# A change to a kernel

A Trainium2 kernel in raw Bass. Each change is traced through the code before it is run; then its result is given, and at the end why.

## The inputs

From the reference program:

~~~python
kernel_name = 'mk_adaln_d2_jaxref_r8_079e14'
~~~

The reference program's inputs, by name, type and shape:

~~~text
L0_attn_x: float32 [16, 512, 128]
L0_attn_A: float32 [128, 16, 16]
L0_attn_Bp: float32 [128, 16]
L0_attn_Cp: float32 [128, 16]
L0_attn_Dp: float32 [128]
L0_attn_Wg: float32 [128, 128]
L0_attn_bg: float32 [128]
L0_attn_gamma: float32 [128]
L0_attn_beta: float32 [128]
L0_ffn_gate_w: float32 [128, 8]
L0_ffn_gate_b: float32 [8]
L0_ffn_expert_w: float32 [8, 128, 128]
L0_ffn_expert_b: float32 [8, 128]
L0_c: float32 [16, 128]
L0_wmod: float32 [128, 768]
L1_attn_Wq: float32 [128, 128]
L1_attn_bq: float32 [128]
L1_attn_Wk: float32 [128, 128]
L1_attn_bk: float32 [128]
L1_attn_Wv: float32 [128, 128]
L1_attn_bv: float32 [128]
L1_attn_Wo: float32 [128, 128]
L1_attn_bo: float32 [128]
L1_ffn_norm_scale: float32 [128]
L1_ffn_gate_w: float32 [128, 8]
L1_ffn_gate_b: float32 [8]
L1_ffn_mlp1_w: float32 [8, 128, 512]
L1_ffn_mlp1_b: float32 [8, 512]
L1_ffn_mlp2_w: float32 [8, 256, 128]
L1_ffn_mlp2_b: float32 [8, 128]
L1_c: float32 [16, 128]
L1_wmod: float32 [128, 768]
~~~

## The kernel

This version passes the check below. Parts that the changes do not touch are left out, as marked.

~~~python
from contextlib import ExitStack
import concourse.bass as bass
from concourse import mybir
from concourse.alu_op_type import AluOpType as ALU
F32 = mybir.dt.float32
BF16 = mybir.dt.bfloat16
I32 = mybir.dt.int32
U32 = mybir.dt.uint32
ACT = mybir.ActivationFunctionType
AX = mybir.AxisListType
P = 128
D = 128
C = 4
N = 16
R = 8
G = D // R
H = 16
HD = D // H
E = 8
I2 = 512
U = 4
EPS = 1e-5
LEVELS = 7
NOWHERE = 1e6
CON = {}
# ... lines 26 to 29 left out
def build(nc, a, out):
    B = a["x"].shape[0]
    NI = B // U
    TILES = B * C
    rows_dram = nc.dram_tensor("rows_dram", [B, len(ROWS) * D], F32).ap()
    taps_dram = nc.dram_tensor("taps_dram", [D, 2 * P], F32)
    ctx = ExitStack()
    names_used = []
    with ctx:
        def sb(name, shape, dt=F32, scope=ctx):
            names_used.append(name)
            return scope.enter_context(nc.sbuf_tensor(f"{name}_{len(names_used)}", shape, dt))
        phase_sems = []
        passed = nc.alloc_semaphore(name="passed")
        def sem(name):
            phase_sems.append(nc.alloc_semaphore(name=name))
            return phase_sems[-1]
        def hold(eng, semaphore, value, i=None):
# ... lines 48 to 56 left out
        ps = ctx.enter_context(nc.psum_tensor("ps", [P, 8, 512], F32))
        con = sb("con", [P, CON_W])
        def k(name, parts=P):
            at, width = CON[name]
            return con[0:parts, at:at + width]
# ... lines 62 to 64 left out
        x_tok = sb("x_tok", [P, TILES, D])
# ... lines 66 to 69 left out
        states_of = sb("states_of", [P, G, 3, P], scope=ssm)
        TO_STATE, CARRY, TO_OUT = range(3)
        toep = [sb(f"toep{u}", [P, R, P], scope=ssm) for u in range(U)]
# ... lines 73 to 84 stand in the diff
            a_in = sb("a_in", [P, 2, G, N], scope=sc)
            a1t = sb("a1t", [P, G, Q], scope=sc)
            odd = sb("odd", [P, QR], scope=sc)
# ... lines 88 to 94 stand in the diff
            wmod = sb("wmod", [P, 2, 6 * D], scope=sc)
            vecs = sb("vecs", [B, 2, D], scope=sc)
# ... lines 97 to 100 left out
            NT1 = U * C
            st = sb("st", [P, TILES, 6], scope=sc)
            mv = sb("mv", [P, TILES, 2], scope=sc)
            rstd = sb("rstd", [P, TILES], scope=sc)
            shift = sb("shift", [P, TILES], scope=sc)
            nrm = [sb(f"nrm{j}", [P, C, D], scope=sc) for j in range(NB)]
            h_t = [sb(f"h_t{u}", [P, C * P], scope=sc) for u in range(U)]
            wmod_room = wmod[:, :, :].rearrange("p l d -> p (l d)")
            sig = [wmod_room[:, u * C * P:(u + 1) * C * P] for u in range(3)] + [sb("sig3", [P, C * P], scope=sc)[:, :]]
            s_x = [sem(f"s_x{j}") for j in range(NI)]
            s_con = sem("s_con")
            s_zero = sem("s_zero")
            s_a = sem("s_a")
            s_c = sem("s_c")
            s_wm = sem("s_wm")
            s_par = sem("s_par")
            s_bc = sem("s_bc")
            s_odd = sem("s_odd")
# ... lines 119 to 125 left out
            s_seed = sem("s_seed")
            s_sqt = sem("s_sqt")
            s_sqtc = sem("s_sqtc")
            s_a1 = sem("s_a1")
            s_cbd = sem("s_cbd")
            s_sqc = sem("s_sqc")
# ... lines 132 to 136 left out
            s_tout = sem("s_tout")
            s_t0 = sem("s_first_toep")
            s_st = sem("p1_stats")
            s_mv = sem("p1_mean_var")
            s_ve = sem("p1_var_eps")
# ... lines 142 to 148 stand in the diff
            s_gs = sem("p1_gate")
# ... lines 150 to 160 stand in the diff
                def _(sp):
                    sp.dma_start(con[:, :], a["con"]).then_inc(s_con, 16)
                    with nc.allow_non_contiguous_dma(reason="small state matrices"):
                        sp.dma_start(a_in[:, 0, :, :], a["A"].rearrange("r n g m -> (r n) g m")).then_inc(s_a, 16)
                    sp.dma_start(ccol[:, :], a["C_col"]).then_inc(s_bc, 16)
# ... lines 166 to 193 stand in the diff
                    sp.wait_ge(s_t0, U * 16)
                @block.gpsimd
                def _(pool):
                    nc.gpsimd.memset(cbd[:, :, :], 0.0).then_inc(s_zero, 1)
                    nc.gpsimd.memset(dcol[:, :], 0.0).then_inc(s_zero, 1)
                    nc.gpsimd.memset(taps[:, :, 0:P], 0.0).then_inc(s_zero, 1)
                    nc.gpsimd.memset(states_of[:, :, CARRY, :], 0.0).then_inc(s_zero, 1)
                    def roots(i):
                        ts = slice(i * NT1, (i + 1) * NT1)
                        pool.wait_ge(s_mv, i + 1)
# ... lines 204 to 229 stand in the diff
                        for t in range(seen[0], seen[0] + many):
                            last = nc.vector.bn_aggr(mv[:, t, :], st[:, t, :])
# ... lines 232 to 237 stand in the diff
                                                sig[b % U].rearrange("p (c t) -> p c t", c=C), ALU.mult).then_inc(s_xr, 1)
                    def put(b):
                        dve.wait_ge(s_xt, b + 1)
                        dst = xg[:, :, b * C:(b + 1) * C]
                        nc.vector.tensor_copy(dst.rearrange("p d c -> p c d"), ps[:, BACK1 + b % 2, :].rearrange("p (c d) -> p c d", c=C)).then_inc(s_w, 1)
                    gates = [(ga0[:, :], sign[0:B, 0:D]), (rowv[:, 4, :], sign[0:B, D:2 * D]),
                             (mod_t[:, GB0, :], sign[:, 2 * D:2 * D + B]), (mod_t[:, GA1, :], sign[:, 2 * D + B:2 * D + 2 * B])]
# ... lines 245 to 251 stand in the diff
                            return
                        dve.wait_ge(s_dv, n)
# ... lines 254 to 271 left out
                    nc.vector.tensor_reduce(odd[:, :], k("group_of").rearrange("p (j q) -> p q j", q=QR), AX.X, ALU.add).then_inc(s_odd, 1)
                    dve.wait_ge(s_odd, 1)
                    dve.wait_ge(s_bc, 2 * 16)
# ... lines 275 to 291 stand in the diff
                            if lv < LEVELS - 1:
                                nc.vector.tensor_copy(power_t[:, gs, m:2 * m + Q], squared(q, 1)[:, :, 0:m + Q]).then_inc(s_sqtc, 1)
# ... lines 294 to 318 stand in the diff
                        if b < B:
                            keep(b)
                        if b == 0:
                            dve.wait_ge(s_fin, 1)
                            nc.vector.tensor_copy(taps[:, :, P:2 * P], ps[:, FIN, :].rearrange("p (g m) -> p g m", m=P)).then_inc(s_tapc, 1)
# ... lines 324 to 329 stand in the diff
                def _(act):
                    with nc.allow_non_contiguous_dma(reason="small state matrices"):
                        act.dma_start(a_in[:, 1, :, :], a["A_t"].rearrange("r n g m -> (r n) g m")).then_inc(s_a, 16)
                    act.wait_ge(s_c, 16)
                    nc.scalar.activation(sg_t[:, :, :], c_t[:, :, :], ACT.Sigmoid).then_inc(s_sig, 1)
                    def modulation():
                        act.wait_ge(s_modT, 1)
                        for j in range(8):
                            last = nc.scalar.activation(mod_t[:, j, :], ps[:, 6, 16 * j:16 * j + B], ACT.Copy,
# ... lines 339 to 341 left out
                        nc.scalar.activation(ga0[:, :], ps[0:B, 7, 0:D], ACT.Copy)
# ... lines 343 to 360 stand in the diff
                                nc.scalar.activation(power[:, gs, m:2 * m + Q], squared(q, 0)[:, :, 0:m + Q], ACT.Copy).then_inc(s_sqc, 1)
# ... lines 362 to 372 stand in the diff
                            act.wait_ge(s_xr, b - U + 1)
# ... lines 374 to 431 stand in the diff
                            last = nc.tensor.transpose(ps[:, TURN + b % 2, c * P:(c + 1) * P], nrm[b % NB][:, c, :], ident)
                        last.then_inc(s_nt, 1)
                    def gate(b):
# ... lines 435 to 437 left out
                        nc.tensor.matmul(ps[:, GATE + b % 2, :], wg[:, :], h_t[b % U][:, :], start=True, stop=True).then_inc(s_gm, 1)
                    def back(b):
# ... lines 440 to 442 left out
                        for c in range(C):
                            last = nc.tensor.transpose(ps[:, BACK1 + b % 2, c * P:(c + 1) * P], nrm[b % NB][:, c, :], ident)
                        last.then_inc(s_xt, 1)
                    def final(n):
                        bank = FIN + n % 2
# ... lines 448 to 473 stand in the diff
                    for b in range(B + 1):
                        if b + 1 < B:
                            turned(b + 1)
                        if b < B:
# ... lines 478 to 487 stand in the diff
            carry = [sb(f"carry{u}", [P, R, TS], scope=sc) for u in range(U)]
            s_toep = [sem(f"p2_toep{u}") for u in range(U)]
# ... lines 490 to 502 left out
            class Group:
# ... lines 504 to 516 left out
                def channels(self, v, first=0, many=R):
                    at = (self.i * U + v) * R + first
# ... lines 519 to 616 left out
        with ExitStack() as sc:
# ... lines 618 to 625 left out
            which = sb("which", [K3, 2], scope=sc)
# ... lines 627 to 677 left out
                    def load(w):
                        src = rows_dram[w:w + 1, 0:2 * D]
                        sp.dma_start(rows[w % W][:, :, :], src.rearrange("o (j d) -> (o j) d", d=D).partition_broadcast(P)).then_inc(s_rows[w % W], 16)
# ... lines 681 to 830 left out
                    def statistics(w):
                        for c in range(C):
                            last = nc.vector.bn_stats(halves[:, c, :], features_of(w * C + c))
                        last.then_inc(s["y_sum"], 1)
                        done(dve, "y_sum", w)
                        for c in range(C):
                            last = nc.vector.bn_aggr(moments[:, w * C + c, :], halves[:, c, :])
                        last.then_inc(s["y_sq"], 1)
                        done(dve, "y_sq", w)
# ... lines 840 to 1000 left out
        VE = HD + 1
        PAY = D + 4
        S = 2
        SP = S * P
# ... lines 1005 to 1022 left out
        first = sb("first", [P, E])
# ... lines 1024 to 1035 left out
        with ExitStack() as sc:
# ... lines 1037 to 1052 left out
            which = sb("which", [3, 2], scope=sc)
# ... lines 1054 to 1058 left out
            mv = [sb(f"mv{j}", [P, C, 2], scope=sc) for j in range(2)]
# ... lines 1060 to 1066 left out
            qk = [sb(f"qk{j}", [P, 2, C * P], scope=sc) for j in range(2)]
            ex = sb("ex", [P, 2, C * P], scope=sc)
            lg = sb("lg", [P, 2, C * P], scope=sc)
            v1 = [sb(f"v1{j}", [P, C, VE, H], scope=sc) for j in range(2)]
# ... lines 1071 to 1074 left out
            skv = [sb(f"skv{j}", [P, C - 1, VE, H], scope=sc) for j in range(2)]
# ... lines 1076 to 1113 left out
            NUM = 4
            Q_PS, K_PS, V_PS = 5, 6, 7
            DEN, X_TURN, STATE = 5, 5, 5
            WO, SPREAD, PAY_TURN, RANK = 6, 6, 6, 6
            BACK, K1, LOGIT = 7, 7, 7
            GROUPS = P // (2 * H)
# ... lines 1120 to 1130 left out
            gs = [nrm0[v][:, :, :].rearrange("p c d -> p (c d)").rearrange("p (f t) -> p f t", f=2) for v in range(2)]
# ... lines 1132 to 1135 left out
            Q = 8
# ... lines 1137 to 1150 left out
            class Tiles:
# ... lines 1152 to 1170 left out
                def at(self, v, many=1):
# ... lines 1172 to 1174 left out
                def packed(self, ahead=0):
                    i = self.i + ahead
                    at = slice(i, i + 1) if isinstance(i, int) else bass.ds(i, 1)
# ... lines 1178 to 1191 left out
            def tile(w, c):
                return x_tok[:, w * C + c, :]
            def seq(w):
                return x_tok[:, w * C:(w + 1) * C, :]
            def of_tile(ap, w, c):
                return ap[:, w * C + c:w * C + c + 1]
# ... lines 1198 to 1204 stand in the diff
                    sp.dma_start(bkf[:, :], a["bqkv"][D:QK].partition_broadcast(3)).then_inc(s["first"], 16)
                    sp.dma_start(wqkv[:, :], a["Wqkv_t"]).then_inc(s["first"], 16)
                    sp.dma_start(b2f, a["b2"].rearrange("e d -> (e d)").partition_broadcast(3)).then_inc(m["bias"], 16)
                    with nc.allow_non_contiguous_dma(reason="one number per partition"):
                        sp.dma_start(bq[:, :], a["bqkv"][0:D].rearrange("(p o) -> p o", o=1)).then_inc(s["first"], 16)
                        by_slot = a["bqkv"][QK:3 * D].rearrange("(h e) -> h e", e=HD)
                        for e in range(HD):
                            sp.dma_start(bv[e * H:(e + 1) * H, :], by_slot[:, e:e + 1]).then_inc(s["slots"], 16)
                        sp.dma_start(ns[:, :], a["ns"].rearrange("(p o) -> p o", o=1)).then_inc(s["weights"], 16)
                    wo_by_slot = a["Wo_t"].rearrange("(h e) d -> h e d", e=HD)
                    for e in range(HD):
                        sp.dma_start(wo[e * H:(e + 1) * H, :], wo_by_slot[:, e, :]).then_inc(s["slots"], 16)
# ... lines 1217 to 1219 left out
                    def load(w):
                        sp.dma_start(rows[w % W][:, :, :], rows_dram[w:w + 1, 2 * D:5 * D].rearrange("o (j d) -> (o j) d", d=D).partition_broadcast(P)).then_inc(
                            s_rows[w % W], 16)
# ... lines 1223 to 1247 left out
                    def body(t, steps):
                        for v in steps:
                            at = t.row(v)
# ... lines 1251 to 1270 left out
                def _(pool):
# ... lines 1272 to 1274 left out
                    nc.gpsimd.tensor_copy(low_heads[:, 0:H], k("head_of"))
                    nc.gpsimd.tensor_copy(high_heads[:, H:2 * H], k("head_of"))
                    for c in range(C):
                        at = 2 * H * (c - 1) if c else H
# ... lines 1279 to 1289 left out
                    def send(w, i):
                        if exists(w):
# ... lines 1292 to 1295 left out
                            t, slot = i // 2, i % 2
# ... lines 1297 to 1326 left out
                def _(act):
# ... lines 1328 to 1442 left out
                    def feat(w):
                        if exists(w):
# ... lines 1445 to 1448 left out
                            nc.scalar.activation(f_t[w % 2][:, :], ps[:, X_TURN, :], ACT.Identity, bias=mod_t[:, SA1, w:w + 1],
                                                 scale=mod_t[:, CA1, w:w + 1]).then_inc(s["feat"], 1)
# ... lines 1451 to 1521 left out
                    def body(t, steps):
                        first = isinstance(t.i, int) and t.i == 0
# ... lines 1524 to 1551 left out
                def _(dve):
# ... lines 1553 to 1572 left out
                    for j in range(2):
# ... lines 1574 to 1577 left out
                        nc.vector.tensor_tensor(b2f[:, :], b2f[:, :], b2r[:, :], ALU.subtract).then_inc(m["split"], 1)
# ... lines 1579 to 1587 left out
                    nc.vector.tensor_copy(earlier[:, :], k("before"))
                    nc.vector.memset(eps[:, :], EPS)
                    nc.vector.memset(restart[:, :, 0:1], 0.0)
                    nc.vector.memset(restart[:, :, 1:C + 1], 1.0)
# ... lines 1592 to 1598 stand in the diff
                        need(dve, "fold", 1)
                        nc.vector.scalar_tensor_tensor(mod_t[:, GA_BO, :], mod_t[:, GA1, :], bvo[:, :], mod_t[:, GA_BO, :], ALU.mult, ALU.add).then_inc(s["folded"], 1)
                    def divided(w):
                        if exists(w):
# ... lines 1603 to 1605 left out
                            nc.vector.tensor_tensor(g_t[:, :], ps[:, NUM, :], rb[:, :], ALU.mult).then_inc(s["att"], 1)
                    def weighted(w, c):
                        if exists(w):
                            g = w * C + c
                            need(dve, "tri", g + 1)
                            need(dve, "qk", w + 1)
                            need(dve, "red", g - 1)
                            q_in = qk[w % 2][:, 0, c * P:(c + 1) * P].unsqueeze(1).to_broadcast([P, HD, P])
# ... lines 1614 to 1623 left out
                    def corrected(w):
                        if exists(w):
# ... lines 1626 to 1628 left out
                            nc.vector.tensor_tensor(qk[w % 2][:, :, :], qk[w % 2][:, :, :], ex[:, :, :], ALU.subtract).then_inc(s["sub"], 1)
                    def softplus(w):
                        if exists(w):
                            need(dve, "sub", w + 1)
                            need(dve, "ln", w + 1)
                            nc.vector.tensor_tensor(qk[w % 2][:, :, :], qk[w % 2][:, :, :], lg[:, :, :], ALU.add).then_inc(s["qk"], 1)
                    def first_cum(w):
                        if exists(w):
                            need(dve, "k1", w + 1)
                            need(dve, "den", w)
                            nc.vector.tensor_tensor(qd[:, :], ps[:, K1, :], qk[w % 2][:, 0, :], ALU.mult).then_inc(s["qd"], 1)
                    def states(w):
                        if exists(w):
                            if w == 0:
                                folded()
# ... lines 1644 to 1651 stand in the diff
                            for c in range(1, C - 1):
                                need(dve, "skv", (C - 2) * w + c - 1)
                                nc.vector.tensor_tensor(skv[w % 2][:, c, :, :], skv[w % 2][:, c, :, :], skv[w % 2][:, c - 1, :, :], ALU.add).then_inc(s["skv"], 1)
# ... lines 1655 to 1854 left out
                    def body(t, steps):
                        for v in steps:
                            if t.exists(v):
                                bank = 2 + 2 * (v % 2)
# ... lines 1859 to 1889 left out
                def _(pe):
# ... lines 1891 to 1936 left out
                    def sums(w, c):
                        if exists(w):
# ... lines 1939 to 1941 left out
                            for e in range(HD):
                                last = nc.tensor.matmul(cum(g)[:, e, :], kv[g % KB][:, e, :], k("upto"), start=True, stop=True)
                            last.then_inc(s["tri"], 1)
                    def reduced(w, c):
                        if exists(w):
                            g = w * C + c
                            if c == 0:
                                need(pe, "folded", 1)
# ... lines 1950 to 1959 stand in the diff
                                    last = nc.tensor.matmul(ps[2 * H * j:2 * H * (j + 1), NUM, c * P:(c + 1) * P], chosen_heads[:, :], qc[g % 2][:, 2 * j + half, :],
                                                            start=(c == 0 and half == 0), stop=(half == 1))
                            last.then_inc(s["red"], 1)
                    def turned(w):
                        if exists(w):
# ... lines 1965 to 1968 left out
                            need(pe, "ds", issued["states"])
# ... lines 1970 to 2055 left out
                    def states(w):
                        if exists(w):
                            if w == 0:
                                pe.wait_ge(s["weights"], 3 * 16)
                                pe.wait_ge(s["slots"], 2 * HD * 16)
                                pe.wait_ge(s["heads"], 1)
                                pe.wait_ge(s["init"], 3)
                                nc.tensor.matmul(ps[:, NUM, 0:1], wo[:, :], bv[:, :], start=True, stop=True).then_inc(s["fold_ps"], 1)
                            need(pe, "abs_q", issued["queries"])
                            need(pe, "relu_q", issued["queries"])
                            need(pe, "rden", issued["denominators"])
                            need(pe, "feat", issued["turned"])
                            need(pe, "ds", issued["states"])
                            issued["states"] += 1
# ... lines 2070 to 2079 stand in the diff
                            if w == 0:
                                pe.wait_ge(s["init"], 3)
# ... lines 2082 to 2117 left out
                    for n in range(B + 6):
                        logits_back(n - 6)
                        turned(n)
# ... lines 2121 to 2129 stand in the diff
                        first_cum(n - 1)
# ... lines 2131 to 2156 left out
                    def body(t, steps):
                        packed = before = None
                        for v in steps:
# ... lines 2160 to 2162 left out
                            if t.exists(v):
                                bank = 2 + 2 * (v % 2)
# ... lines 2165 to 2191 left out
def constants():
    import numpy as np
    q = np.arange(P)
    parts = dict(
        ident=np.eye(P),
        upto=q[:, None] <= q[None],
        before=q[:, None] < q[None],
        ones=np.ones((P, P)),
        group_of=q[:, None] // N == np.arange(R)[None],
        head_of=q[:, None] // HD == np.arange(H)[None],
# ... lines 2202 to 2244 left out
~~~

## The check

Each version is built for the chip and then run in the instruction-level simulator with its race detector on. The run must end, and the outputs must be finite and agree with the reference within bounds. A version can fail by a data race, a semaphore race, a deadlock, NaN or inf, wrong values, a read of memory that it has not written, or a refusal by the build. The simulator fills memory that was never written with NaN and refuses most reads of bytes that still belong to an earlier tile.

## Change 1, to the kernel above

~~~diff
--- before.py
+++ after.py
@@ -73,12 +73,14 @@
         wg = sb("wg", [P, D], scope=ssm)
         bg = sb("bg", [P, 1], scope=ssm)
         with ExitStack() as sc:
-            QR = 2
+            QR = 4
             Q = QR * N
-            QUADS = P // Q
-            GQ = G // QUADS
+            HALVES = P // Q
+            FOURS = 4
+            GQ = G // FOURS
+            TQ = P // FOURS
             NB = 8
-            SLOTS = QUADS * LEVELS
+            SLOTS = FOURS * LEVELS
             power = sb("power", [P, G, P + Q], scope=sc)
             power_t = sb("power_t", [P, G, P + Q], scope=sc)
             wout, vin = power[:, :, 0:P], power_t[:, :, 0:P]
@@ -88,7 +90,7 @@
             bcol = sb("bcol", [P, G], scope=sc)
             ccol = sb("ccol", [P, G], scope=sc)
             dcol = sb("dcol", [P, GQ], scope=sc)
-            cbd = sb("cbd", [P, G, Q], scope=sc)
+            cbd = sb("cbd", [P, G, TQ], scope=sc)
             taps = sb("taps", [P, GQ, 2 * P], scope=sc)
             c_t = sb("c_t", [P, 2, B], scope=sc)
             sg_t = sb("sg_t", [P, 2, B], scope=sc)
@@ -142,7 +144,7 @@
             s_rs = sem("p1_rstd")
             s_sh = sem("p1_shift")
             s_n = sem("p1_normed")
-            s_np = sem("p1_normed_pool")
+            s_nd = sem("p1_normed_dve")
             s_nt = sem("p1_transposed")
             s_h = sem("p1_modulated")
             s_gm = sem("p1_gate_product")
@@ -150,11 +152,12 @@
             s_xr = sem("p1_gated")
             s_xt = sem("p1_back")
             s_w = sem("p1_written")
-            BY_ACT = 2
             TURN, GATE, BACK1, FIN = 0, 2, 4, 6
+            EARLY = 3
+            by_act = [C] * EARLY + [1 if b < 12 else 2 for b in range(EARLY, B)]
             def squared(q, which):
                 return ps[:, 2 * q + which, :].rearrange("p (g n) -> p g n", g=GQ)
-            def of_quad(j):
+            def of_half(j):
                 return slice(j * Q, (j + 1) * Q)
             with nc.Block() as block:
                 @block.sync
@@ -166,28 +169,28 @@
                     sp.dma_start(bcol[:, :], a["B_col"]).then_inc(s_bc, 16)
                     sp.dma_start(c_t[:, :, :], a["c_t"]).then_inc(s_c, 16)
                     sp.dma_start(wmod[:, :, :], a["wmod"]).then_inc(s_wm, 16)
-                    def load(j):
-                        h0 = slice(j * U, (j + 1) * U)
-                        sp.dma_start(x_tok[:, j * NT1:(j + 1) * NT1, :], a["x"][h0].rearrange("b (c p) d -> p (b c) d", p=P)).then_inc(s_x[j], 16)
-                    load(0)
+                    def load(b):
+                        sp.dma_start(x_tok[:, b * C:(b + 1) * C, :], a["x"][b].rearrange("(c p) d -> p c d", p=P)).then_inc(s_x[b // U], 16)
+                    for b in range(U):
+                        load(b)
                     sp.dma_start(wg[:, :], a["Wg_t"]).then_inc(s_par, 16)
                     sp.dma_start(bg[:, :], a["bg"]).then_inc(s_par, 16)
                     sp.dma_start(bo[:, :], a["bo"]).then_inc(s_par, 16)
                     for j, name in enumerate(("gamma", "beta")):
                         sp.dma_start(vecs[:, j, :], a[name].partition_broadcast(B)).then_inc(s_par, 16)
-                    load(1)
                     sp.wait_ge(s_zero, 2)
                     with nc.allow_non_contiguous_dma(reason="one number per channel"):
-                        for j in range(QUADS):
-                            sp.dma_start(dcol[j * Q:j * Q + R, :], a["D_col"].rearrange("r (g j) -> j r g", j=QUADS)[j]).then_inc(s_par, 16)
-                    for j in range(2, NI):
-                        load(j)
+                        for j in range(FOURS):
+                            sp.dma_start(dcol[j * TQ:j * TQ + R, :], a["D_col"].rearrange("r (g j) -> j r g", j=FOURS)[j]).then_inc(s_par, 16)
+                    for b in range(U, B):
+                        sp.wait_ge(s_sqt, 2 * (b - U) + 2)
+                        load(b)
                     sp.wait_ge(s_rows, 1)
                     sp.dma_start(rows_dram, rowv[:, :, :].rearrange("b j d -> b (j d)")).then_inc(s_rout, 16)
                     sp.wait_ge(s_tap, 1)
-                    for j in range(QUADS):
-                        sp.dma_start(taps_dram.ap().rearrange("(g j r) t -> j r g t", j=QUADS, r=R)[j], taps[j * Q:j * Q + R, :, :]).then_inc(s_tout, 16)
-                    sp.wait_ge(s_tout, QUADS * 16)
+                    for j in range(FOURS):
+                        sp.dma_start(taps_dram.ap().rearrange("(g j r) t -> j r g t", j=FOURS, r=R)[j], taps[j * TQ:j * TQ + R, :, :]).then_inc(s_tout, 16)
+                    sp.wait_ge(s_tout, FOURS * 16)
                     for u in range(U):
                         sp.dma_start(toep[u][:, :, :], bass.AP(taps_dram, u * (R * 2 * P) + 1, [[1, P], [2 * P, R], [1, P]])).then_inc(s_t0, 16)
                     sp.wait_ge(s_rout, 16)
@@ -204,26 +207,16 @@
                         nc.gpsimd.tensor_scalar(rstd[:, ts], mv[:, ts, 1], EPS, None, ALU.add).then_inc(s_ve, 1)
                         pool.wait_ge(s_ve, i + 1)
                         nc.gpsimd.tensor_tensor(rstd[:, ts], rstd[:, ts], k("minus_half"), ALU.pow).then_inc(s_rs, 1)
-                        pool.wait_ge(s_rs, i + 1)
-                    def norm(b):
-                        if b >= NB:
-                            pool.wait_ge(s_xt, b - NB + 1)
-                        for c in range(C):
-                            t = b * C + c
-                            last = nc.gpsimd.tensor_scalar(nrm[b % NB][:, c, :], x_tok[:, t, :], mv[:, t, 0:1], rstd[:, t:t + 1], ALU.subtract, ALU.mult)
-                        last.then_inc(s_np, 1)
                     pool.wait_ge(s_con, 16)
                     for i in range(NI):
                         roots(i)
-                        for b in range(max(i * U, BY_ACT), (i + 1) * U):
-                            norm(b)
                 @block.vector
                 def _(dve):
                     seen = [0]
                     def statistics(many):
                         for t in range(seen[0], seen[0] + many):
                             if t % NT1 == 0:
-                                dve.wait_ge(s_x[t // NT1], 16)
+                                dve.wait_ge(s_x[t // NT1], 16 * U)
                             last = nc.vector.bn_stats(st[:, t, :], x_tok[:, t, :])
                         last.then_inc(s_st, many)
                         dve.wait_ge(s_st, seen[0] + many)
@@ -232,6 +225,18 @@
                             if t % NT1 == NT1 - 1:
                                 last.then_inc(s_mv, 1)
                         seen[0] += many
+                    def shifts(i):
+                        ts = slice(i * NT1, (i + 1) * NT1)
+                        dve.wait_ge(s_rs, i + 1)
+                        nc.vector.scalar_tensor_tensor(shift[:, ts], mv[:, ts, 0], -1.0, rstd[:, ts], ALU.mult, ALU.mult).then_inc(s_sh, 1)
+                    def norm(b):
+                        dve.wait_ge(s_rs, b // U + 1)
+                        if b >= NB:
+                            dve.wait_ge(s_xt, b - NB + 1)
+                        for c in range(by_act[b], C):
+                            t = b * C + c
+                            last = nc.vector.tensor_scalar(nrm[b % NB][:, c, :], x_tok[:, t, :], mv[:, t, 0:1], rstd[:, t:t + 1], ALU.subtract, ALU.mult)
+                        last.then_inc(s_nd, 1)
                     def keep(b):
                         dve.wait_ge(s_gs, b + 1)
                         nc.vector.tensor_tensor(nrm[b % NB][:, :, ::-1], h_t[b % U][:, :].rearrange("p (c t) -> p c t", c=C),
@@ -245,7 +250,7 @@
                     def gate_step(n):
                         if n == 0:
                             dve.wait_ge(s_modv, 2)
-                            dve.wait_ge(s_par, (5 + QUADS) * 16)
+                            dve.wait_ge(s_par, (5 + FOURS) * 16)
                             for g, sg in gates:
                                 last = nc.vector.tensor_scalar(sg, g, 0.0, 2.0, ALU.is_ge, ALU.mult)
                             last.then_inc(s_dv, 1)
@@ -275,17 +280,16 @@
                     nc.vector.tensor_copy(power[:, :, 0:1], ccol[:, :].unsqueeze(2))
                     nc.vector.tensor_copy(power_t[:, :, 0:1], bcol[:, :].unsqueeze(2))
                     dve.wait_ge(s_a, 2 * 16)
-                    for which, dst in enumerate((power, power_t)):
-                        for q in range(QR):
-                            last = nc.vector.tensor_scalar(dst[:, :, 1 + q * N:1 + (q + 1) * N], a_in[:, which, :, :], odd[:, q:q + 1], None, ALU.mult)
+                    for q in range(QR):
+                        last = nc.vector.tensor_scalar(power[:, :, 1 + q * N:1 + (q + 1) * N], a_in[:, 0, :, :], odd[:, q:q + 1], None, ALU.mult)
                     last.then_inc(s_seed, 1)
                     dve.wait_ge(s_sig, 1)
                     nc.vector.tensor_tensor(sg_t[:, :, :], c_t[:, :, :], sg_t[:, :, :], ALU.mult).then_inc(s_silu, 1)
                     for lv in range(LEVELS):
                         m = 1 << lv
-                        for q in range(QUADS):
-                            slot = QUADS * lv + q
-                            if slot == 2 * QUADS:
+                        for q in range(FOURS):
+                            slot = FOURS * lv + q
+                            if slot == 2 * FOURS:
                                 statistics(8)
                             gs = slice(GQ * q, GQ * (q + 1))
                             dve.wait_ge(s_sqt, slot + 1)
@@ -294,25 +298,23 @@
                             else:
                                 nc.vector.tensor_copy(power_t[:, gs, m:2 * m], squared(q, 1)[:, :, 0:m])
                                 dve.wait_ge(s_zero, 4)
-                                for j in range(2, QUADS):
-                                    last = nc.vector.tensor_copy(states_of[of_quad(j), gs, CARRY, of_quad(j)], squared(q, 1)[of_quad(j), :, m:m + Q])
-                                last.then_inc(s_sqtc, 1)
+                                nc.vector.tensor_copy(states_of[of_half(1), gs, CARRY, of_half(1)], squared(q, 1)[of_half(1), :, m:m + Q]).then_inc(s_sqtc, 1)
                             if 12 <= slot < 17:
                                 gate_step(slot - 12)
                             if slot == 17:
                                 dve.wait_ge(s_zero, 1)
                                 nc.vector.tensor_tensor(cbd[:, :, 0:R], ccol[:, :].unsqueeze(2).to_broadcast([P, G, R]),
                                                         k("group_of").unsqueeze(1).to_broadcast([P, G, R]), ALU.mult).then_inc(s_cbd, 1)
-                            if slot == 18:
-                                for q1 in range(QR):
-                                    last = nc.vector.tensor_scalar(a1t[:, :, q1 * N:(q1 + 1) * N], a_in[:, 1, :, :], odd[:, q1:q1 + 1], None, ALU.mult)
-                                last.then_inc(s_a1, 1)
-                            if slot == 19:
-                                dve.wait_ge(s_rs, 1)
-                                ts = slice(0, BY_ACT * C)
-                                nc.vector.scalar_tensor_tensor(shift[:, ts], mv[:, ts, 0], -1.0, rstd[:, ts], ALU.mult, ALU.mult).then_inc(s_sh, 1)
-                            if slot >= 2 * QUADS:
-                                statistics(2 if slot < 20 else 1)
+                            if 18 <= slot < 18 + QR:
+                                q1 = slot - 18
+                                nc.vector.tensor_scalar(a1t[:, :, q1 * N:(q1 + 1) * N], a_in[:, 1, :, :], odd[:, q1:q1 + 1], None, ALU.mult).then_inc(s_a1, 1)
+                            if slot == 16:
+                                shifts(0)
+                            if slot == 25:
+                                shifts(1)
+                            if slot >= 2 * FOURS:
+                                statistics(2)
+                    norm(EARLY)
                     for b in range(B + 1):
                         if b >= 1:
                             put(b - 1)
@@ -324,6 +326,12 @@
                             dve.wait_ge(s_tapc, 1)
                             dve.wait_ge(s_zero, 3)
                             nc.vector.scalar_tensor_tensor(taps[:, :, P:P + 1], taps[:, :, P:P + 1], 1.0, dcol[:, :].unsqueeze(2), ALU.add, ALU.add).then_inc(s_tap, 1)
+                        if b == 2:
+                            shifts(2)
+                        if b == 7:
+                            shifts(3)
+                        if b + EARLY + 1 < B:
+                            norm(b + EARLY + 1)
                         if seen[0] < TILES:
                             statistics(min(3, TILES - seen[0]))
                 @block.scalar
@@ -343,18 +351,25 @@
                         nc.scalar.activation(rowv[:, 3, :], ps[0:B, 7, D:2 * D], ACT.Copy)
                         nc.scalar.activation(rowv[:, 2, :], ps[0:B, 7, 2 * D:3 * D], ACT.Copy, bias=1.0)
                         nc.scalar.activation(rowv[:, 4, :], ps[0:B, 7, 3 * D:4 * D], ACT.Copy).then_inc(s_modv, 1)
-                    def norm(b):
-                        act.wait_ge(s_sh, 1)
-                        for c in range(C):
+                    act.wait_ge(s_odd, 1)
+                    act.wait_ge(s_a, 2 * 16)
+                    for q in range(QR):
+                        last = nc.scalar.activation(power_t[:, :, 1 + q * N:1 + (q + 1) * N], a_in[:, 1, :, :], ACT.Copy, scale=odd[:, q:q + 1])
+                    last.then_inc(s_seed, 1)
+                    def norm(b, first, many):
+                        act.wait_ge(s_sh, b // U + 1)
+                        if b >= NB:
+                            act.wait_ge(s_xt, b - NB + 1)
+                        for c in range(first, first + many):
                             t = b * C + c
                             last = nc.scalar.activation(nrm[b % NB][:, c, :], x_tok[:, t, :], ACT.Identity, bias=shift[:, t:t + 1], scale=rstd[:, t:t + 1])
-                        last.then_inc(s_n, 1)
+                        last.then_inc(s_n, many)
                     for lv in range(LEVELS):
                         m = 1 << lv
                         if lv == 2:
                             modulation()
-                        for q in range(QUADS):
-                            slot = QUADS * lv + q
+                        for q in range(FOURS):
+                            slot = FOURS * lv + q
                             gs = slice(GQ * q, GQ * (q + 1))
                             act.wait_ge(s_sqt, slot + 1)
                             if lv < LEVELS - 1:
@@ -362,11 +377,9 @@
                             else:
                                 nc.scalar.activation(power[:, gs, m:2 * m], squared(q, 0)[:, :, 0:m], ACT.Copy)
                                 act.wait_ge(s_zero, 4)
-                                for j in range(2):
-                                    last = nc.scalar.activation(states_of[of_quad(j), gs, CARRY, of_quad(j)], squared(q, 0)[of_quad(j), :, m:m + Q], ACT.Copy)
-                                last.then_inc(s_sqc, 1)
-                            if slot in (20, 22):
-                                norm((slot - 20) // 2)
+                                nc.scalar.activation(states_of[of_half(0), gs, CARRY, of_half(0)], squared(q, 0)[of_half(0), :, m:m + Q], ACT.Copy).then_inc(s_sqc, 1)
+                            if slot >= SLOTS - EARLY * C:
+                                norm((slot - SLOTS) // C + EARLY, slot % C, 1)
                     def modulated(b):
                         act.wait_ge(s_nt, b + 1)
                         if b >= U:
@@ -374,58 +387,59 @@
                         nc.scalar.activation(h_t[b % U][:, :], ps[:, TURN + b % 2, :], ACT.Identity,
                                              bias=mod_t[:, SA0, b:b + 1], scale=mod_t[:, CA0, b:b + 1]).then_inc(s_h, 1)
                     modulated(0)
+                    norm(EARLY, 0, by_act[EARLY])
                     for b in range(B):
                         if b + 1 < B:
                             modulated(b + 1)
                         act.wait_ge(s_gm, b + 1)
                         nc.scalar.activation(sig[b % U], ps[:, GATE + b % 2, :], ACT.Sigmoid, bias=bg[:, :]).then_inc(s_gs, 1)
-                        if 1 <= b <= 2 * QUADS:
-                            q, which = (b - 1) % QUADS, (TO_STATE, TO_OUT)[(b - 1) // QUADS]
+                        if 1 <= b <= 2 * FOURS:
+                            q, which = (b - 1) % FOURS, (TO_STATE, TO_OUT)[(b - 1) // FOURS]
                             act.wait_ge(s_fin, b + 1)
                             nc.scalar.activation(states_of[:, GQ * q:GQ * (q + 1), which, :],
                                                  ps[:, FIN + b % 2, :].rearrange("p (g m) -> p g m", m=P), ACT.Copy).then_inc(s_fc, 1)
+                        if b + EARLY + 1 < B:
+                            norm(b + EARLY + 1, 0, by_act[b + EARLY + 1])
                 @block.tensor
                 def _(pe):
                     def modulation():
                         pe.wait_ge(s_silu, 1)
                         pe.wait_ge(s_wm, 16)
-                        pe.wait_ge(s_sqc, 2 * QUADS)
-                        pe.wait_ge(s_sqtc, 2 * QUADS)
+                        pe.wait_ge(s_sqc, 2 * FOURS)
+                        pe.wait_ge(s_sqtc, 2 * FOURS)
                         for j, (l, part) in enumerate(((0, 0), (0, 1), (0, 3), (0, 4), (0, 5), (1, 0), (1, 1), (1, 2))):
                             last = nc.tensor.matmul(ps[:, 6, 16 * j:16 * j + B], wmod[:, l, part * D:(part + 1) * D],
                                                     sg_t[:, l, :], start=True, stop=True)
                         last.then_inc(s_modT, 1)
                         nc.tensor.matmul(ps[0:B, 7, 0:D], sg_t[:, 0, :], wmod[:, 0, 2 * D:3 * D], start=True, stop=True)
                         nc.tensor.matmul(ps[0:B, 7, D:4 * D], sg_t[:, 1, :], wmod[:, 1, 3 * D:6 * D], start=True, stop=True).then_inc(s_mod, 1)
-                    pe.wait_ge(s_seed, 1)
+                    pe.wait_ge(s_seed, 2)
                     for lv in range(LEVELS):
                         m = 1 << lv
                         if lv == 2:
                             modulation()
-                        for q in range(QUADS):
-                            slot = QUADS * lv + q
+                        for q in range(FOURS):
+                            slot = FOURS * lv + q
                             if lv:
-                                pe.wait_ge(s_sqc, slot - QUADS + 1)
-                                pe.wait_ge(s_sqtc, slot - QUADS + 1)
-                            if lv == 2 and q == QUADS - 1:
+                                pe.wait_ge(s_sqc, slot - FOURS + 1)
+                                pe.wait_ge(s_sqtc, slot - FOURS + 1)
+                            if lv == 2 and q == FOURS - 1:
                                 pe.wait_ge(s_modv, 2)
                             for which, (left, right) in enumerate(((power_t, power), (power, power_t))):
                                 for n in range(GQ):
                                     g = GQ * q + n
-                                    for j in range(QUADS):
-                                        width = m if lv == LEVELS - 1 and which != j // 2 else m + Q
-                                        if which and width > m and lv == LEVELS - 1:
-                                            nc.tensor.matmul(ps[of_quad(j), 2 * q + 1, n * P + m:n * P + m + Q], power_t[of_quad(j), g, m:m + Q],
-                                                             power[of_quad(j), g, m:m + Q], start=True, stop=True)
-                                            width = m
-                                        last = nc.tensor.matmul(ps[of_quad(j), 2 * q + which, n * P:n * P + width], left[of_quad(j), g, m:m + Q],
-                                                                right[of_quad(j), g, 0:width], start=True, stop=True)
+                                    for j in range(HALVES):
+                                        width = m + Q if lv < LEVELS - 1 or which == j == 0 else m
+                                        if which and j and lv == LEVELS - 1:
+                                            nc.tensor.matmul(ps[of_half(j), 2 * q + 1, n * P + m:n * P + m + Q], power_t[of_half(j), g, m:m + Q],
+                                                             power[of_half(j), g, m:m + Q], start=True, stop=True)
+                                        last = nc.tensor.matmul(ps[of_half(j), 2 * q + which, n * P:n * P + width], left[of_half(j), g, m:m + Q],
+                                                                right[of_half(j), g, 0:width], start=True, stop=True)
                             last.then_inc(s_sqt, 1)
                     def turned(b):
-                        if b < BY_ACT:
-                            pe.wait_ge(s_n, b + 1)
-                        else:
-                            pe.wait_ge(s_np, b - BY_ACT + 1)
+                        pe.wait_ge(s_n, sum(by_act[:b + 1]))
+                        if b >= EARLY:
+                            pe.wait_ge(s_nd, b - EARLY + 1)
                         if b >= 2:
                             pe.wait_ge(s_h, b - 1)
                         for c in range(C):
@@ -448,26 +462,26 @@
                         if n == 0:
                             pe.wait_ge(s_cbd, 1)
                             for g in range(G):
-                                last = nc.tensor.matmul(ps[of_quad(g % QUADS), bank, g // QUADS * P:(g // QUADS + 1) * P], cbd[:, g, :], vin[:, g, :],
+                                last = nc.tensor.matmul(ps[TQ * (g % FOURS):TQ * (g % FOURS + 1), bank, g // FOURS * P:(g // FOURS + 1) * P], cbd[:, g, :], vin[:, g, :],
                                                         start=True, stop=True)
                         else:
                             if n == 2:
                                 pe.wait_ge(s_tapc, 1)
                             if n > 2:
                                 pe.wait_ge(s_fc, n - 2)
-                            q = (n - 1) % QUADS
-                            if n > QUADS:
-                                pe.wait_ge(s_a1, 1)
+                            q = (n - 1) % FOURS
+                            if n > FOURS:
+                                pe.wait_ge(s_a1, QR)
                             for at in range(GQ):
                                 g = GQ * q + at
-                                if n <= QUADS:
+                                if n <= FOURS:
                                     last = nc.tensor.transpose(ps[:, bank, at * P:(at + 1) * P], vin[:, g, :], ident)
                                 else:
-                                    for j in range(QUADS):
-                                        last = nc.tensor.matmul(ps[of_quad(j), bank, at * P:(at + 1) * P], a1t[of_quad(j), g, :], wout[of_quad(j), g, :],
+                                    for j in range(HALVES):
+                                        last = nc.tensor.matmul(ps[of_half(j), bank, at * P:(at + 1) * P], a1t[of_half(j), g, :], wout[of_half(j), g, :],
                                                                 start=True, stop=True)
                         last.then_inc(s_fin, 1)
-                    pe.wait_ge(s_par, (5 + QUADS) * 16)
+                    pe.wait_ge(s_par, (5 + FOURS) * 16)
                     pe.wait_ge(s_sqc, SLOTS)
                     pe.wait_ge(s_sqtc, SLOTS)
                     turned(0)
@@ -478,10 +492,13 @@
                             gate(b)
                         if b >= 1:
                             back(b - 1)
-                        if b <= 2 * QUADS:
+                        if b <= 2 * FOURS:
                             final(b)
         with ExitStack() as sc:
             TS = B * C
+            QR = 2
+            Q = QR * N
+            QUADS = P // Q
             odd = sb("odd", [P, QR], scope=sc)
             ends = [sb(f"ends{u}", [P, TS], scope=sc) for u in range(U)]
             endm = [sb(f"endm{u}", [P, TS], scope=sc) for u in range(U)]
@@ -1198,7 +1215,7 @@
             def cum(g):
                 return ps[:, 2 * (g % 2):2 * (g % 2) + 2, :].rearrange("p b (e t) -> p (b e) t", t=P)
             def state_ps():
-                return ps[:, STATE, 0:(C - 1) * VE * (H // GROUPS)].rearrange("p (e h) -> p e h", h=H // GROUPS)
+                return ps[:, STATE, 0:(C - 1) * VE * H].rearrange("p (c e h) -> p c e h", c=C - 1, e=VE)
             with nc.Block() as block:
                 @block.sync
                 def _(sp):
@@ -1592,7 +1609,7 @@
                     nc.vector.memset(taken[0][:, :, 0:1], 0.0)
                     nc.vector.tensor_scalar(slot0[:, :], k("iota"), float(CAP), None, ALU.mult).then_inc(s["init"], 1)
                     dve.wait_ge(s["init"], 3)
-                    mask = k("head_of").rearrange("p (j h) -> p j h", j=GROUPS).unsqueeze(1).to_broadcast([P, (C - 1) * VE, GROUPS, H // GROUPS])
+                    mask = k("head_of").unsqueeze(1).unsqueeze(1).to_broadcast([P, C - 1, VE, H])
                     def folded():
                         need(dve, "fold_ps", 1)
                         nc.vector.tensor_copy(bvo[:, :], ps[:, NUM, 0:1]).then_inc(s["fold"], 1)
@@ -1644,8 +1661,7 @@
                             need(dve, "st_ps", w + 1)
                             need(dve, "red", C * (w - 1))
                             need(dve, "den", w - 1)
-                            nc.vector.tensor_tensor(skv[w % 2][:, :, :, :].rearrange("p c e (j h) -> p (c e) j h", j=GROUPS),
-                                                    state_ps().unsqueeze(2).to_broadcast([P, (C - 1) * VE, GROUPS, H // GROUPS]), mask, ALU.mult).then_inc(s["ds"], 1)
+                            nc.vector.tensor_tensor(skv[w % 2][:, :, :, :], state_ps(), mask, ALU.mult).then_inc(s["ds"], 1)
                     def prefixes(w):
                         if exists(w):
                             need(dve, "ds", w + 1)
@@ -1950,10 +1966,8 @@
                                 need(pe, "att", w)
                             else:
                                 need(pe, "skv", (C - 2) * (w + 1))
-                                for j in range(GROUPS):
-                                    nc.tensor.matmul(ps[2 * H * j:2 * H * (j + 1), NUM, c * P:(c + 1) * P],
-                                                     skv[w % 2][:, c - 1, 2 * j:2 * j + 2, :].rearrange("p e h -> p (e h)"),
-                                                     qk[w % 2][:, 0, c * P:(c + 1) * P], start=True, stop=False)
+                                nc.tensor.matmul(ps[:, NUM, c * P:(c + 1) * P], skv[w % 2][:, c - 1, 0:HD, :].rearrange("p e h -> p (e h)"),
+                                                 qk[w % 2][:, 0, c * P:(c + 1) * P], start=True, stop=False)
                             need(pe, "qc", g + 1)
                             for half, chosen_heads in enumerate((low_heads, high_heads)):
                                 for j in range(GROUPS):
@@ -2070,10 +2084,8 @@
                             need(pe, "v", w + 1)
                             need(pe, "qk", w + 1)
                             for c in range(C - 1):
-                                for j in range(GROUPS):
-                                    at = 2 * H * j
-                                    last = nc.tensor.matmul(state_ps()[at:at + 2 * H, c * VE:(c + 1) * VE, :], qk[w % 2][:, 1, c * D + at:c * D + at + 2 * H],
-                                                            v1[w % 2][:, c, :, H // GROUPS * j:H // GROUPS * (j + 1)], start=True, stop=True)
+                                last = nc.tensor.matmul(state_ps()[:, c, :, :].rearrange("p e h -> p (e h)"), qk[w % 2][:, 1, c * D:(c + 1) * D],
+                                                        v1[w % 2][:, c, :, :].rearrange("p e h -> p (e h)"), start=True, stop=True)
                             last.then_inc(s["st_ps"], 1)
                     def ranks(w):
                         if exists(w):
@@ -2121,9 +2133,9 @@
                         sums(n - 2, 2)
                         reduced(n - 2, 0)
                         reduced(n - 2, 1)
-                        states(n - 1)
                         back(n - 3)
                         spread(n - 2)
+                        states(n - 1)
                         ranks(n - 6)
                         sums(n - 2, 3)
                         turn_pay(n - 5)
~~~

### Trace

1. Hunks in order.
- Constants: QR 2→4, so Q = 64; HALVES = 2, FOURS = 4, TQ = 32; `power`, `power_t`, `a1t` and `odd` grow.
- `cbd` takes width TQ.
- `s_np` becomes `s_nd`; `by_act`, `EARLY` and `of_half` are added.
- SP: x is loaded per batch, with `s_sqt` waits; `dcol` and `taps` use FOURS and TQ.
- Pool: `norm` and the last `s_rs` wait go.
- DVE: `shifts` and `norm` are added; the `power_t` seed leaves; CARRY, `a1t` and statistics are rescheduled.
- ACT: seeds `power_t`; `norm` is split by tile.
- PE: halves instead of quads, `s_seed` 2, new waits in `turned`.
- Second scope: QR, Q and QUADS are set again.
- Last phase: `state_ps`, `mask`, the DVE product, `reduced` and `states` use full 128-row matmuls; `states(n - 1)` moves after `spread(n - 2)`.

2. Seed. `odd` sums `group_of` as "p (j q) -> p q j" with q=4, so odd[p, q] is 1 where p//16 mod 4 is q. Columns 1+16q of both buffers cover 1..64, giving a 64×64 block diagonal per half. DVE writes column 0 of both and the rest of `power`. ACT writes columns 1..64 of `power_t` after `s_odd` 1 and `s_a` 32. Does PE see both? Each engine increments `s_seed` once, the total is 2, and PE waits for 2; the Trainium skill's PSUM page calls the ScalarE and VectorE queues strict FIFO. ACT and DVE are unordered on `power_t` but touch disjoint columns. The ACT scale is a [P, 1] operand, which the skill's ScalarE page allows for ACTIVATE. It does not settle any builder restriction specific to Copy.

3. Squaring. At level 0, m=1, 65 columns are read and columns 1..65 are written. At level 5, m=32, the width is 96 and 32..127 are written, inside 192. At level 6, m=64, the width is 128, which ends exactly at n*P+128, so four groups fill 512 fp32, one bank. `which == j == 0` is true only for half 0, which=0, and puts A^128 in bank 2q. For half 1, which=1, the extra matmul `power_t` by `power` fills columns 64..127 of bank 2q+1. ACT reads half 0 of bank 2q and DVE half 1 of bank 2q+1, each written first. Is anything overwritten early? Copies wait for `s_sqt` of the slot, after both products; PE re-enters a bank only after `s_sqc` and `s_sqtc` reach slot-3. The halves output to partitions 0–63 and 64–127, different quadrants, so two row tiles never share bank × quadrant.

4. Loads and statistics. B is 16: `s_x[j]` receives four increments of 16 and the wait is for 64, the full total. Load 4 waits for `s_sqt` 2, load 7 for 8, load 11 for 16, load 15 for 24, out of 28. DVE has seen 10 tiles after slot 8, 16 after slot 11, 32 after slot 19, 48 after slot 27. Tile 16 is first read at slot 12, after `s_sqt` 13; tile 32 at slot 20, after 21; tile 48 in the b loop. Each required load is released by then. The `dcol` transfers that `gate_step(0)` needs precede SP's `s_sqt` waits, so no cycle arises there.

5. Roots and shifts. `s_mv` becomes 1 at slot 11, 2 at slot 19, 3 at slot 27. The last 16 tiles go three per pass, b=0..5, giving 4 at b=5. `shifts(0)` is at slot 16, `shifts(1)` at 25, `shifts(2)` at b=2, `shifts(3)` at b=7: each after its group. The removed Pool wait guarded Pool's own `norm`; later roots write another slice, and DVE now waits for `s_rs` itself.

6. Norm counts. ACT slots 16..27 map to batches 0,0,0,0,1,...,2 with c = slot%4, so `s_n` is 12. Batch 3 adds 1; batches 12..15 add 2 each. `turned(0)` waits 4, `turned(3)` waits 13 and `s_nd` 1, `turned(15)` waits 12+9+8=29 and `s_nd` 13. DVE calls `norm(3)` and then `norm(4)`..`norm(15)`, 13 calls, each with at least two tiles.

7. Could the b loop lock? ACT at b=8 does `norm(12)`, needing `s_sh` 4; DVE gives it at b=7 after `s_gs` 8, which ACT issued at b=7. At b=4 `norm(8)` needs `s_sh` 3 (DVE b=2) and `s_xt` 1 (PE b=1). PE at b needs `turned(b+1)`, normed at iteration b-3. No wait points forward. Slot reuse: `norm(8)` overwrites `nrm[0]` only after `s_xt` 1, which follows `turned(0)`, `keep(0)` and `back(0)`, so both writers are ordered.

8. `final`. n=0 still writes 32 rows per g%4 from 32-wide `cbd`, zeroed then filled. For n=5..8, `a1t` is four products, slots 18..21, `s_a1` total 4 = QR. Outputs are [64, 128] per half. Off-block entries in CARRY are exact zeros.

9. Space. Growth is 2×2048 for the powers, 2048 for `a1t` and 8 for `odd`, 6152 bytes; declarations are left out, so no total can be formed. Second scope: QR, Q and QUADS regain 2, 32, 4. Whether omitted lines name anything else removed cannot be seen.

10. States. 3·9·16 = 432 columns fit one bank. Each c writes [128, 144] from `qk` (128 columns) and `v1` flattened. The DVE mask [P,3,9,16] keeps h = p//8, the same entries the grouped form kept; one operand is PSUM, one SBUF. The three starts clear bits only, and nothing accumulates there.

11. `reduced`. Lhs columns (e h) 0..127 put rows 32j..32j+31 at e=2j,2j+1, as before. The start=True matmul sets bits on columns c*P..; the following start=False matmuls add there. Clearing the bank's other bits harms no open group, since chunk c ends before c+1 starts.

12. Moving `states(n - 1)`. Bank 5 is state; `back` uses 7 and `spread` 6, so neither shares its bank. Could `spread(n - 2)` or `back(n - 3)` wait on something DVE does after its `states(n - 1)`? That DVE order and those waits are left out. In the printed part, `states` already waits for `rden` of every issued denominator, and DVE's needs are `red` 4(n-2), through window n-3, and `den` n-2. No printed wait of theirs closes a cycle. At n=1 `folded` meets `fold_ps` from PE `states(0)`, with no `reduced` yet.

13. Forecast. No printed line yields a fault. The riskiest new access is ACT's seed into `power_t` beside DVE's column 0; `pe.wait_ge(s_seed, 2)` closes it. Residual risk is the moved `states` call against omitted lines and the ACT operand form. A pass is expected.

Verdict before the run: it passes the check (chance of passing: 77 in 100).

### Result

The version passed the check. It also gave the right result on a Trainium2 chip.

## Why change 1 passed

A near version failed with a semaphore race:

~~~text
SemaphoreRace: DVE (I-165) waits for semaphore $101 s_x0 >= 16, which can be met by SP (I-58) (incremented it to 16) and also by SP (I-61) (incremented it to 64): on hardware the wait may pass after either.
~~~

From that version to this one:

~~~diff
--- before.py
+++ after.py
@@ -217,5 +217,5 @@
                         for t in range(seen[0], seen[0] + many):
                             if t % NT1 == 0:
-                                dve.wait_ge(s_x[t // NT1], 16)
+                                dve.wait_ge(s_x[t // NT1], 16 * U)
                             last = nc.vector.bn_stats(st[:, t, :], x_tok[:, t, :])
                         last.then_inc(s_st, many)
~~~

The place most easily broken is the x load. `load(b)` now issues one transfer per batch, each with `.then_inc(s_x[b // U], 16)`, so with `U = 4` every `s_x[j]` collects 4 × 16 = 64. The line that keeps it right is `dve.wait_ge(s_x[t // NT1], 16 * U)`: only the full total lets `bn_stats` begin on the `NT1` = 16 tiles of that group.

The near version differs in that line alone and waits for 16. Its message says `s_x0 >= 16` can be met by SP I-58, which brings the count to 16, and also by SP I-61, which brings it to 64. The value 16 therefore does not name one transfer, and tiles of the other batches may still be landing.

The rule comes from the message, and the Trainium skill's DMA page supports it: a semaphore shared by transfers in flight can reach 16 through increments of several transfers, and nothing orders the 16 engines. At 64 every increment has arrived.

The later groups add SP waits on `s_sqt` of at most 24 of 28, and PE reaches each of them with x tiles of earlier groups only: the waits up to 8 need no x tile, and 24 needs groups 0 and 1. The chip run agreed too; the near version's behaviour on a chip is not run.

The trace in hindsight. The forecast was right. Step 4 decided it: four increments of 16 per `s_x[j]`, a wait for 64, and SP waits of 2, 8, 16 and 24 on `s_sqt` recount correctly, as do 10, 16, 32 and 48 tiles seen. The norm counts of step 6 (12, 13, 29; 13 DVE calls) and the 6152 bytes of step 9 also recount. Steps 9 and 12 rested partly on left-out lines: the space total and the order around the moved `states(n - 1)`. The pass settles both, and also the doubt in step 2 about the ACT `Copy` with `scale=odd[:, q:q + 1]`.

To carry over. When one DMA is split into several that increment the same semaphore, check that every wait on it was raised to the full sum of the transfers it guards, since a partial value names no particular transfer while the transfers are not ordered among themselves.
